# DLRM tower kernel: slot order, step plan, last-tile dot windows, hot-table split order and layer-2 PSUM banks reworked

A Trainium2 kernel in raw Bass, reviewed for correctness before it was run.

## The reference

~~~python
import numpy as np
import jax
import jax.numpy as jnp
def _softmax(x, axis=-1):
    return jax.nn.softmax(x, axis=axis)
def _gelu(x):
    return jax.nn.gelu(x, approximate=True)
def _silu(x):
    return jax.nn.silu(x)
def _sigmoid(x):
    return jax.nn.sigmoid(x)
def _layernorm(x, axis=-1, eps=1e-05):
    m = jnp.mean(x, axis=axis, keepdims=True)
    v = jnp.var(x, axis=axis, keepdims=True)
    return (x - m) / jnp.sqrt(v + eps)
def _scatter_add(tgt, idx, src, axis=0):
    return tgt.at[idx].add(src)
def _segment_sum(src, seg, n):
    return jax.ops.segment_sum(src, seg, n)
kernel_name = 'mk_dlrm_tower_d1_rec_r8_602d09'
def setup_inputs(seed: int=0):
    np.random.seed(seed)
    _w = jnp.asarray
    def _rec_inputs():
        import jax
        import jax.numpy as jnp
        _tk = jax.random.key(seed)
        dense_ctx = jax.random.normal(jax.random.fold_in(_tk, 190), (512, 16), jnp.float32)
        ids = jnp.stack([jax.random.randint(jax.random.fold_in(_tk, 200 + f), (512,), 0, v, jnp.int32) for f, v in enumerate([125000, 1000, 12500, 12500, 1250, 12500, 12500, 12500, 1250, 12500, 12500, 12500, 1000, 1000, 1250, 1000, 12500, 1000, 1250, 1000, 1000, 1000, 1000, 1000, 1000, 1000, 1000])], axis=1)
        tbl_0 = 0.05 * jax.random.normal(jax.random.fold_in(_tk, 500 + 0), (125000, 128), jnp.float32)
        tbl_1 = 0.05 * jax.random.normal(jax.random.fold_in(_tk, 500 + 1), (1000, 128), jnp.float32)
        tbl_2 = 0.05 * jax.random.normal(jax.random.fold_in(_tk, 500 + 2), (12500, 128), jnp.float32)
        tbl_3 = 0.05 * jax.random.normal(jax.random.fold_in(_tk, 500 + 3), (12500, 128), jnp.float32)
        tbl_4 = 0.05 * jax.random.normal(jax.random.fold_in(_tk, 500 + 4), (1250, 128), jnp.float32)
        tbl_5 = 0.05 * jax.random.normal(jax.random.fold_in(_tk, 500 + 5), (12500, 128), jnp.float32)
        tbl_6 = 0.05 * jax.random.normal(jax.random.fold_in(_tk, 500 + 6), (12500, 128), jnp.float32)
        tbl_7 = 0.05 * jax.random.normal(jax.random.fold_in(_tk, 500 + 7), (12500, 128), jnp.float32)
        tbl_8 = 0.05 * jax.random.normal(jax.random.fold_in(_tk, 500 + 8), (1250, 128), jnp.float32)
        tbl_9 = 0.05 * jax.random.normal(jax.random.fold_in(_tk, 500 + 9), (12500, 128), jnp.float32)
        tbl_10 = 0.05 * jax.random.normal(jax.random.fold_in(_tk, 500 + 10), (12500, 128), jnp.float32)
        tbl_11 = 0.05 * jax.random.normal(jax.random.fold_in(_tk, 500 + 11), (12500, 128), jnp.float32)
        tbl_12 = 0.05 * jax.random.normal(jax.random.fold_in(_tk, 500 + 12), (1000, 128), jnp.float32)
        tbl_13 = 0.05 * jax.random.normal(jax.random.fold_in(_tk, 500 + 13), (1000, 128), jnp.float32)
        tbl_14 = 0.05 * jax.random.normal(jax.random.fold_in(_tk, 500 + 14), (1250, 128), jnp.float32)
        tbl_15 = 0.05 * jax.random.normal(jax.random.fold_in(_tk, 500 + 15), (1000, 128), jnp.float32)
        tbl_16 = 0.05 * jax.random.normal(jax.random.fold_in(_tk, 500 + 16), (12500, 128), jnp.float32)
        tbl_17 = 0.05 * jax.random.normal(jax.random.fold_in(_tk, 500 + 17), (1000, 128), jnp.float32)
        tbl_18 = 0.05 * jax.random.normal(jax.random.fold_in(_tk, 500 + 18), (1250, 128), jnp.float32)
        tbl_19 = 0.05 * jax.random.normal(jax.random.fold_in(_tk, 500 + 19), (1000, 128), jnp.float32)
        tbl_20 = 0.05 * jax.random.normal(jax.random.fold_in(_tk, 500 + 20), (1000, 128), jnp.float32)
        tbl_21 = 0.05 * jax.random.normal(jax.random.fold_in(_tk, 500 + 21), (1000, 128), jnp.float32)
        tbl_22 = 0.05 * jax.random.normal(jax.random.fold_in(_tk, 500 + 22), (1000, 128), jnp.float32)
        tbl_23 = 0.05 * jax.random.normal(jax.random.fold_in(_tk, 500 + 23), (1000, 128), jnp.float32)
        tbl_24 = 0.05 * jax.random.normal(jax.random.fold_in(_tk, 500 + 24), (1000, 128), jnp.float32)
        tbl_25 = 0.05 * jax.random.normal(jax.random.fold_in(_tk, 500 + 25), (1000, 128), jnp.float32)
        tbl_26 = 0.05 * jax.random.normal(jax.random.fold_in(_tk, 500 + 26), (1000, 128), jnp.float32)
        _rk = jax.random.fold_in(_tk, 7)
        W_top1 = 0.0521996 * jax.random.normal(jax.random.fold_in(_tk, 801), (367, 512), jnp.float32)
        W_top2 = 0.0441942 * jax.random.normal(jax.random.fold_in(_tk, 802), (512, 256), jnp.float32)
        W_top3 = 0.0625 * jax.random.normal(jax.random.fold_in(_tk, 803), (256, 1), jnp.float32)
        b_top1 = jnp.zeros((512,), jnp.float32)
        b_top2 = jnp.zeros((256,), jnp.float32)
        return (dense_ctx, ids, tbl_0, tbl_1, tbl_2, tbl_3, tbl_4, tbl_5, tbl_6, tbl_7, tbl_8, tbl_9, tbl_10, tbl_11, tbl_12, tbl_13, tbl_14, tbl_15, tbl_16, tbl_17, tbl_18, tbl_19, tbl_20, tbl_21, tbl_22, tbl_23, tbl_24, tbl_25, tbl_26, W_top1, b_top1, W_top2, b_top2, W_top3)
    dense_ctx, ids, tbl_0, tbl_1, tbl_2, tbl_3, tbl_4, tbl_5, tbl_6, tbl_7, tbl_8, tbl_9, tbl_10, tbl_11, tbl_12, tbl_13, tbl_14, tbl_15, tbl_16, tbl_17, tbl_18, tbl_19, tbl_20, tbl_21, tbl_22, tbl_23, tbl_24, tbl_25, tbl_26, W_top1, b_top1, W_top2, b_top2, W_top3 = _rec_inputs()
    def _L0_rec_setup():
        import jax, jax.numpy as jnp
        import numpy as np
        def _tri_indices(num_feas):
            return np.array([i * num_feas + j for j in range(1, num_feas) for i in range(j)], dtype=np.int32)
        key = jax.random.key(seed)
        batch, num_feas, embed_dim = (2048, 27, 128)
        inputs = jax.random.normal(key, (batch, num_feas, embed_dim), dtype=jnp.float32)
        return {'inputs': inputs, 'num_feas': num_feas}
    _L0_rec_all = _L0_rec_setup()
    _L0_rec_in = {k: v for k, v in _L0_rec_all.items() if k in ()}
    del _L0_rec_all
    return {'dense_ctx': dense_ctx, 'ids': ids, 'tbl_0': tbl_0, 'tbl_1': tbl_1, 'tbl_2': tbl_2, 'tbl_3': tbl_3, 'tbl_4': tbl_4, 'tbl_5': tbl_5, 'tbl_6': tbl_6, 'tbl_7': tbl_7, 'tbl_8': tbl_8, 'tbl_9': tbl_9, 'tbl_10': tbl_10, 'tbl_11': tbl_11, 'tbl_12': tbl_12, 'tbl_13': tbl_13, 'tbl_14': tbl_14, 'tbl_15': tbl_15, 'tbl_16': tbl_16, 'tbl_17': tbl_17, 'tbl_18': tbl_18, 'tbl_19': tbl_19, 'tbl_20': tbl_20, 'tbl_21': tbl_21, 'tbl_22': tbl_22, 'tbl_23': tbl_23, 'tbl_24': tbl_24, 'tbl_25': tbl_25, 'tbl_26': tbl_26, 'W_top1': W_top1, 'b_top1': b_top1, 'W_top2': W_top2, 'b_top2': b_top2, 'W_top3': W_top3}
def reference(dense_ctx, ids, tbl_0, tbl_1, tbl_2, tbl_3, tbl_4, tbl_5, tbl_6, tbl_7, tbl_8, tbl_9, tbl_10, tbl_11, tbl_12, tbl_13, tbl_14, tbl_15, tbl_16, tbl_17, tbl_18, tbl_19, tbl_20, tbl_21, tbl_22, tbl_23, tbl_24, tbl_25, tbl_26, W_top1, b_top1, W_top2, b_top2, W_top3):
    import jax
    import jax.numpy as jnp
    def _L0_rec_ref(inputs, num_feas):
        import jax, jax.numpy as jnp
        import numpy as np
        def _tri_indices(num_feas):
            return np.array([i * num_feas + j for j in range(1, num_feas) for i in range(j)], dtype=np.int32)
        dot = jnp.einsum('bnd,bmd->bnm', inputs, inputs)
        idx = jnp.asarray(_tri_indices(num_feas))
        flat = dot.reshape(inputs.shape[0], num_feas * num_feas)
        return flat[:, idx]
    e = jnp.stack([tbl_0[ids[:, 0]], tbl_1[ids[:, 1]], tbl_2[ids[:, 2]], tbl_3[ids[:, 3]], tbl_4[ids[:, 4]], tbl_5[ids[:, 5]], tbl_6[ids[:, 6]], tbl_7[ids[:, 7]], tbl_8[ids[:, 8]], tbl_9[ids[:, 9]], tbl_10[ids[:, 10]], tbl_11[ids[:, 11]], tbl_12[ids[:, 12]], tbl_13[ids[:, 13]], tbl_14[ids[:, 14]], tbl_15[ids[:, 15]], tbl_16[ids[:, 16]], tbl_17[ids[:, 17]], tbl_18[ids[:, 18]], tbl_19[ids[:, 19]], tbl_20[ids[:, 20]], tbl_21[ids[:, 21]], tbl_22[ids[:, 22]], tbl_23[ids[:, 23]], tbl_24[ids[:, 24]], tbl_25[ids[:, 25]], tbl_26[ids[:, 26]]], axis=1)
    z = _L0_rec_ref(e, 27)
    z = z.reshape(z.shape[0], -1)
    h = jnp.concatenate([z, dense_ctx], axis=1)
    h = jnp.maximum(h @ W_top1 + b_top1, 0.0)
    h = jnp.maximum(h @ W_top2 + b_top2, 0.0)
    y = h @ W_top3
    return y
_drawn_inputs = setup_inputs
def setup_inputs(seed=0):
    import zlib
    import numpy as np
    out = dict(_drawn_inputs(seed))
    spreads = {'b_top1': (0.0, 0.1), 'b_top2': (0.0, 0.1)}
    factors = {}
    for name, (base, spread) in spreads.items():
        noise = np.random.default_rng([zlib.crc32(name.encode()), seed]).standard_normal(out[name].shape)
        drawn = base * np.exp(spread * noise) if base else spread * noise
        out[name] = jnp.asarray(drawn.astype(out[name].dtype))
    for name, factor in factors.items():
        out[name] = (out[name] * factor).astype(out[name].dtype)
    return out
~~~

## The kernel before

This version passed the check below.

~~~python
from contextlib import ExitStack
import numpy as np
import concourse.bass as bass
from concourse import mybir
P = 128
T = 4
B = T * P
F = 27
EARLY = 24
SLOTS = 32
DENSE = 16
H1, H2 = 512, 256
HOT = 9
CH = 8
HR = 125
BATCH = 2
RING = 5
WARM = 2
RAWS = 2
SPLITS = 2 * BATCH
PER = 4
WG = [12, 12, 8]
W = len(WG)
PITCH = 128
KT = 4
N1, N2 = H1 // P, H2 // P
V = [125000, 1000, 12500, 12500, 1250, 12500, 12500, 12500, 1250, 12500, 12500, 12500, 1000,
     1000, 1250, 1000, 12500, 1000, 1250, 1000, 1000, 1000, 1000, 1000, 1000, 1000, 1000]
HOT_F = [f for f in range(F) if V[f] == CH * HR][:HOT]
GAT_F = [f for f in range(F) if f not in HOT_F]
LATE = F - EARLY
NE = len(GAT_F) - LATE
ORDER = GAT_F[:NE] + HOT_F + GAT_F[NE:]
GG = [list(range(a, min(a + PER, NE))) for a in range(0, NE, PER)] + [list(range(EARLY, F))]
LG = len(GG) - 1
BATCHES = [list(range(a, min(a + BATCH, HOT))) for a in range(0, HOT, BATCH)]
F32 = mybir.dt.float32
F32R = mybir.dt.float32r
I32 = mybir.dt.int32
U32 = mybir.dt.uint32
ALU = mybir.AluOpType
ACT = mybir.ActivationFunctionType
def parts(k):
    return [(0, CH // 2), (CH // 2, CH)] if k < BATCH else [(0, CH)]
def pieces(k, c):
    if k < BATCH:
        return (c // (CH // 2)) * len(BATCHES[0]) + k + 1
    return 2 * len(BATCHES[0]) + k - len(BATCHES[0]) + 1
def loads(b):
    return [(k,) + parts(k)[i] for i in range(len(parts(BATCHES[b][0]))) for k in BATCHES[b]]
def plan():
    steps = []
    turns = [(t, g) for t in range(T) for g in range(len(GG))]
    arrival, due = {}, 5.0
    for t, g in turns:
        due += 1.04 * len(GG[g])
        arrival[t, g] = due
    now = 7.0
    for b in range(len(BATCHES)):
        for half in range(2):
            steps.append(("hot", b, half))
            now += 1.71 * len(BATCHES[b])
            if turns and arrival[turns[0]] < now:
                steps.append(("turn",) + turns.pop(0))
                now += 0.4
    for t in range(T - 1):
        mine = [("turn",) + turns.pop(0) for _ in range(len(turns)) if turns[0][0] <= t]
        mlp = [("l1", t - 1, 0), ("l2", t - 1, 0), ("l3", t - 1, 0)] if t else []
        if t < 2:
            steps += mine
            for w in range(W):
                steps.append(("dots", t, w))
                if mlp:
                    steps.append(mlp.pop(0))
        else:
            ahead = [x for x in mine[:-1]]
            for x in mlp:
                if ahead:
                    steps.append(ahead.pop(0))
                steps.append(x)
            steps += ahead + mine[-1:]
            steps += [("dots", t, w) for w in range(W)]
    last = [("turn",) + x for x in turns]
    mlp = [("l1", T - 2, 0), ("l2", T - 2, 0), ("l3", T - 2, 0)]
    ahead = last[:-1]
    for x in mlp:
        steps.append(ahead.pop(0))
        steps.append(x)
    steps += ahead + [("dots", T - 1, w) for w in range(W - 1)] + last[-1:]
    steps += [("dots", T - 1, W - 1), ("late", T - 1, 0)]
    steps += [("l1", T - 1, 0), ("l2", T - 1, 0), ("l3", T - 1, 0)]
    return steps
def build(nc, ids, ids_hot, dense, tables, w1, b1, w2, b2, w3, consts, take_c, out):
    steps = plan()
    turns = [(t, g) for kind, t, g in steps if kind == "turn"]
    dots = [(kind, t, w) for kind, t, w in steps if kind in ("dots", "late")]
    with ExitStack() as ctx:
        def sb(name, shape, dt=F32):
            return ctx.enter_context(nc.sbuf_tensor(name, shape, dt))
        def sem(name):
            return ctx.enter_context(nc.semaphore(name))
        ids_sb = sb("ids_sb", [P, T * F], I32)
        csb = sb("csb", [P, P + CH])
        mask = sb("mask", [P, KT - 1], I32)
        warm = sb("warm", [P, 512])
        idsb = sb("idsb", [P, 2, BATCH * B], I32)
        raw = sb("raw", [P, RAWS, CH, P])
        hi = sb("hi", [P, SPLITS, CH, P], F32R)
        lo = sb("lo", [P, SPLITS, CH, P], F32R)
        onehot = sb("onehot", [P, RING, BATCH * B], F32R)
        E = sb("E", [P, 2, len(GAT_F), P])
        eT = sb("eT", [P, B, SLOTS])
        G = sb("G", [P, T, KT, P])
        w1_sb = sb("w1_sb", [P, KT, H1])
        w2_sb = sb("w2_sb", [P, N1, H2])
        wb = sb("wb", [P, N1 + 2 * N2])
        dn = sb("dn", [P, T, DENSE])
        h1 = sb("h1", [P, N1, P])
        h2 = sb("h2", [P, N2, P])
        y = sb("y", [P, T])
        ident = csb[:, 0:P]
        ps = ctx.enter_context(nc.psum_tensor("ps", [P, 8, 512], F32))
        TURN, MLP = 6, 7
        ids_in, const_in, dense_in, w_in = sem("ids_in"), sem("const_in"), sem("dense_in"), sem("w_in")
        idsb_in = [sem(f"idsb_in{b}") for b in range(len(BATCHES))]
        piece_in = [sem(f"piece_in{i}") for i in range(sum(len(loads(b)) for b in range(len(BATCHES))))]
        gathered = {(t, g): sem(f"gathered{t}_{g}") for t in range(T) for g in range(len(GG))}
        warm_set, pads_set, late_set = sem("warm_set"), sem("pads_set"), sem("late_set")
        hi_done, lo_done = sem("hi_done"), sem("lo_done")
        onehot_done, onehot_used, hot_out = sem("onehot_done"), sem("onehot_used"), sem("hot_out")
        turn_done, turn_out = sem("turn_done"), sem("turn_out")
        dense_turned, dense_out = sem("dense_turned"), sem("dense_out")
        dots_done, base_out, dots_out = sem("dots_done"), sem("base_out"), sem("dots_out")
        l1_done, l1_out_s, l1_out_v = sem("l1_done"), sem("l1_out_s"), sem("l1_out_v")
        l2_done, l2_out_s, l2_out_v = sem("l2_done"), sem("l2_out_s"), sem("l2_out_v")
        l3_done, l3_out, stored = sem("l3_done"), sem("l3_out"), sem("stored")
        block = ctx.enter_context(nc.Block())
        def own(i, s, w, first, step, n):
            kind, t, win = dots[i]
            bank = 3 * (i % 2)
            ng, g0, pitch = (WG[win], sum(WG[:win]), PITCH) if kind == "dots" else (P // 4, 0, 4 * LATE)
            src = ps[32 * s:32 * s + 32, bank:bank + 3, :].rearrange("p k c -> p (k c)")
            src = src[:, 0:ng * pitch].rearrange("p (g c) -> p g c", c=pitch)
            a = s * w + first
            src = src[:, :, a:a + step * (n - 1) + 1:step].rearrange("p g k -> p k g")
            return src, slice(4 * g0 + s, 4 * (g0 + ng), 4), ng
        def width(t):
            return F if t < T - 1 else EARLY
        def base(copy, i, s):
            t = dots[i][1]
            for m in range(4):
                k = KT if m < LATE and width(t) == F else KT - 1
                src, cols, _ = own(i, s, width(t), EARLY // 2 + m, 4, k)
                last = copy(G[32 * m:32 * m + 32, t, 0:k, cols], src)
            return last
        def late(copy, i, quads):
            t = dots[i][1]
            for s in quads:
                for m in range(LATE):
                    src, cols, _ = own(i, s, LATE, m, 1, 1)
                    last = copy(G[32 * m:32 * m + 32, t, KT - 1:KT, cols], src)
            return last
        def l1_bank(t, n):
            return (TURN if t == T - 1 and n >= 2 else MLP)
        @block.sync
        def _(sp):
            sp.dma_start(ids_sb[:, :], ids).then_inc(ids_in, 16)
            i = 0
            for b, ks in enumerate(BATCHES):
                if b >= 2:
                    sp.wait_ge(onehot_done, CH * (b - 1))
                sp.dma_start(idsb[0:HR, b % 2, 0:len(ks) * B],
                             ids_hot[:, ks[0] * B:(ks[-1] + 1) * B].to_broadcast([HR, len(ks) * B])
                             ).then_inc(idsb_in[b], 16)
                if b == 0:
                    sp.dma_start(csb[:, :], consts).then_inc(const_in, 16)
                for k, c0, c1 in loads(b):
                    if k >= RAWS:
                        sp.wait_ge(lo_done, pieces(k - RAWS, CH - 1))
                    sp.dma_start(raw[0:HR, k % RAWS, c0:c1, :],
                                 tables[HOT_F[k]].rearrange("(p c) d -> p c d", c=CH)[:, c0:c1, :]
                                 ).then_inc(piece_in[i], 16)
                    i += 1
                if b == 0:
                    sp.dma_start(dn[:, :, :], dense.rearrange("(p t) f -> p t f", t=T)).then_inc(dense_in, 16)
                if b == 1:
                    sp.dma_start(w1_sb[:, :, :], w1).then_inc(w_in, 16)
                    sp.dma_start(w2_sb[:, :, :], w2.rearrange("(k p) n -> p k n", p=P)).then_inc(w_in, 16)
                    sp.dma_start(wb[:, 0:N1], b1).then_inc(w_in, 16)
                    sp.dma_start(wb[:, N1:N1 + N2], b2).then_inc(w_in, 16)
                    sp.dma_start(wb[:, N1 + N2:], w3).then_inc(w_in, 16)
                    sp.dma_start(mask[:, :], take_c).then_inc(w_in, 16)
            sp.wait_ge(l3_out, T)
            sp.dma_start(out.rearrange("(p t) f -> p (t f)", t=T), y[:, :]).then_inc(stored, 16)
            sp.wait_ge(stored, 16)
        @block.gpsimd
        def _(pool):
            pool.memset(warm[:, :], 0.0).then_inc(warm_set, 1)
            pool.wait_ge(ids_in, 16)
            for t in range(T):
                for g, slots in enumerate(GG):
                    if t >= 2:
                        pool.wait_ge(turn_done, turns.index((t - 2, g)) + 1)
                    for slot in slots:
                        f = ORDER[slot]
                        pool.indirect_dma_start(
                            out=E[:, t % 2, GAT_F.index(f), :], out_offset=None, in_=tables[f],
                            in_offset=bass.IndirectOffsetOnAxis(
                                ap=ids_sb[:, t * F + f:t * F + f + 1].bitcast(U32), axis=0),
                        ).then_inc(gathered[t, g], 16)
        @block.tensor
        def _(pe):
            def hot(b, half):
                if half == 0 and b >= 2:
                    pe.wait_ge(hot_out, BATCH * (b - 1))
                for c in range(half * CH // 2, (half + 1) * CH // 2):
                    u = CH * b + c
                    pe.wait_ge(onehot_done, u + 1)
                    for j, k in enumerate(BATCHES[b]):
                        if c % (CH // 2) == 0:
                            pe.wait_ge(hi_done, pieces(k, c))
                            pe.wait_ge(lo_done, pieces(k, c))
                        cols = onehot[0:HR, u % RING, j * B:(j + 1) * B]
                        bank = (BATCH * b + j) % 4
                        pe.matmul(ps[:, bank, :], hi[0:HR, k % SPLITS, c, :], cols,
                                  start=(c == 0), stop=False)
                        mm = pe.matmul(ps[:, bank, :], lo[0:HR, k % SPLITS, c, :], cols,
                                       start=False, stop=(c == CH - 1))
                    mm.then_inc(onehot_used, 1)
            def turn(t, g):
                i = turns.index((t, g))
                pe.wait_ge(gathered[t, g], 16 * len(GG[g]))
                if i == 0:
                    pe.wait_ge(dense_out, 1)
                else:
                    pe.wait_ge(turn_out, i)
                for q, slot in enumerate(GG[g]):
                    mm = pe.transpose(ps[:, TURN, q * P:(q + 1) * P],
                                      E[:, t % 2, GAT_F.index(ORDER[slot]), :], ident)
                mm.then_inc(turn_done, 1)
            def window(kind, t, w):
                i = dots.index((kind, t, w))
                if kind == "late":
                    pe.wait_ge(turn_out, turns.index((t, LG)) + 1)
                elif w == 0:
                    pe.wait_ge(turn_out, turns.index((t, LG if t < T - 1 else LG - 1)) + 1)
                    if t == 0:
                        pe.wait_ge(pads_set, 1)
                        pe.wait_ge(hot_out, HOT)
                    if t == T - 1:
                        pe.wait_ge(late_set, 1)
                if i >= 2:
                    pe.wait_ge(dots_out, i - 1)
                bank = 3 * (i % 2)
                ng, g0 = (WG[w], sum(WG[:w])) if kind == "dots" else (P // 4, 0)
                f0, f1 = (0, width(t)) if kind == "dots" else (EARLY, F)
                pitch = PITCH if kind == "dots" else 4 * LATE
                for g in range(ng):
                    c0 = t * P + 4 * (g0 + g)
                    at = g * pitch
                    mm = pe.matmul(ps[:, bank + at // 512, at % 512:at % 512 + 4 * (f1 - f0)],
                                   eT[:, c0:c0 + 4, :].rearrange("p s f -> p (s f)"),
                                   eT[:, c0:c0 + 4, f0:f1], start=True, stop=True)
                mm.then_inc(dots_done, 1)
            def layer1(t):
                split = t == T - 1
                if t == 0:
                    pe.wait_ge(w_in, 96)
                else:
                    pe.wait_ge(l3_out, t)
                if split:
                    pe.wait_ge(turn_out, len(turns))
                pe.wait_ge(dots_out, dots.index(("dots", t, W - 1)) + 1)
                for k in range(KT):
                    if split and k == KT - 1:
                        pe.wait_ge(dots_out, len(dots))
                    r = P if k < KT - 1 else 96 + DENSE
                    for n in range(N1):
                        first = k == 0 and n in ((0, 2) if split else (0,))
                        mm = pe.matmul(ps[:, l1_bank(t, n), n * P:(n + 1) * P],
                                       w1_sb[0:r, k, n * P:(n + 1) * P], G[0:r, t, k, :],
                                       start=first, stop=(k == KT - 1), skip_group_check=True)
                        if k == KT - 1 and n % 2:
                            mm.then_inc(l1_done, 1)
            def layer2(t):
                for k in range(N1):
                    if t == T - 1 and k >= 2:
                        pe.wait_ge(l1_out_v, 1)
                    else:
                        pe.wait_ge(l1_out_s, N1 * t + k + 1 if t == T - 1 else N1 * (t + 1))
                    for n in range(N2):
                        bank = (2 if t == T - 1 else 0)
                        mm = pe.matmul(ps[:, bank + n if t == T - 1 else MLP, n * P:(n + 1) * P],
                                       w2_sb[:, k, n * P:(n + 1) * P], h1[:, k, :],
                                       start=(k == 0 and (n == 0 or t == T - 1)), stop=(k == N1 - 1),
                                       skip_group_check=True)
                mm.then_inc(l2_done, 1)
            def layer3(t):
                pe.wait_ge(l2_out_s, t + 1)
                if t == T - 1:
                    pe.wait_ge(l2_out_v, 1)
                for k in range(N2):
                    mm = pe.matmul(ps[:, MLP, 0:1], h2[:, k, :], wb[:, N1 + N2 + k:N1 + N2 + k + 1],
                                   start=(k == 0), stop=(k == N2 - 1))
                mm.then_inc(l3_done, 1)
            pe.wait_ge(warm_set, 1)
            for _ in range(WARM):
                pe.matmul(ps[:, MLP, :], warm[:, 0:P], warm[:, :], start=True, stop=True)
            pe.wait_ge(const_in, 16)
            for n, (kind, a, b) in enumerate(steps):
                if kind == "hot":
                    hot(a, b)
                elif kind == "turn":
                    turn(a, b)
                elif kind in ("dots", "late"):
                    window(kind, a, b)
                elif kind == "l1":
                    layer1(a)
                elif kind == "l2":
                    layer2(a)
                else:
                    layer3(a)
                if n == 0:
                    pe.wait_ge(dense_in, 16)
                    for t in range(T):
                        mm = pe.transpose(ps[0:DENSE, TURN, t * P:(t + 1) * P], dn[:, t, :], ident)
                    mm.then_inc(dense_turned, 1)
        @block.vector
        def _(dve):
            def low(k, c0, c1):
                dve.wait_ge(hi_done, pieces(k, c0))
                if k >= SPLITS:
                    dve.wait_ge(onehot_used, CH * ((k - SPLITS) // BATCH + 1))
                dve.tensor_tensor(lo[0:HR, k % SPLITS, c0:c1, :], raw[0:HR, k % RAWS, c0:c1, :],
                                  hi[0:HR, k % SPLITS, c0:c1, :].bitcast(F32), ALU.subtract
                                  ).then_inc(lo_done, 1)
            def columns(b, c):
                u, n = CH * b + c, len(BATCHES[b]) * B
                if c == 0:
                    dve.wait_ge(idsb_in[b], 16)
                if u >= RING:
                    dve.wait_ge(onehot_used, u - RING + 1)
                dve.tensor_scalar(onehot[0:HR, u % RING, 0:n], idsb[0:HR, b % 2, 0:n],
                                  csb[0:HR, P + c:P + c + 1], None, ALU.is_equal
                                  ).then_inc(onehot_done, 1)
            dve.memset(eT[:, (T - 1) * P:, EARLY:F], 0.0).then_inc(late_set, 1)
            dve.memset(eT[:, :, F:SLOTS], 0.0).then_inc(pads_set, 1)
            dve.wait_ge(const_in, 16)
            for b in range(len(BATCHES)):
                nxt = loads(b + 1) if b + 1 < len(BATCHES) else []
                mine = loads(0) if b == 0 else []
                for c in range(CH):
                    columns(b, c)
                    for _ in range(2):
                        if mine and c in (1, 3):
                            low(*mine.pop(0))
                    if nxt and c in ((5, 7) if b == 0 else (2, 5)):
                        low(*nxt.pop(0))
            for i, (kind, t, w) in enumerate(dots):
                if kind == "dots":
                    if i == 0:
                        dve.wait_ge(w_in, 96)
                    for s in range(4):
                        dve.wait_ge(base_out, 4 * i + s + 1)
                        for m in range(4):
                            src, cols, ng = own(i, s, width(t), m, 4, KT - 1)
                            op = dve.copy_predicated(
                                G[32 * m:32 * m + 32, t, 0:KT - 1, cols],
                                mask[32 * m:32 * m + 32, :].unsqueeze(2).to_broadcast([32, KT - 1, ng]), src)
                    op.then_inc(dots_out, 1)
                else:
                    dve.wait_ge(dots_done, i + 1)
                    late(lambda d, s: dve.tensor_copy(d, s), i, (0, 1))
                    dve.wait_ge(base_out, 4 * i + 1)
                    dve.engine_nop().then_inc(dots_out, 1)
            dve.wait_ge(l1_done, 2 * T)
            for k in (2, 3):
                op = dve.tensor_scalar(h1[:, k, :], ps[:, l1_bank(T - 1, k), k * P:(k + 1) * P],
                                       wb[:, k:k + 1], 0.0, ALU.add, ALU.max)
            op.then_inc(l1_out_v, 1)
            dve.wait_ge(l2_done, T)
            dve.tensor_scalar(h2[:, 1, :], ps[:, 3, P:2 * P], wb[:, N1 + 1:N1 + 2], 0.0,
                              ALU.add, ALU.max).then_inc(l2_out_v, 1)
        @block.scalar
        def _(act):
            def high(i, k, c0, c1):
                act.wait_ge(piece_in[i], 16)
                if k >= SPLITS:
                    act.wait_ge(onehot_used, CH * ((k - SPLITS) // BATCH + 1))
                act.copy(hi[0:HR, k % SPLITS, c0:c1, :], raw[0:HR, k % RAWS, c0:c1, :]).then_inc(hi_done, 1)
            high_todo = [x for b in range(len(BATCHES)) for x in loads(b)]
            n_high = 0
            for _ in range(len(loads(0))):
                high(n_high, *high_todo[n_high])
                n_high += 1
            for n, (kind, a, b) in enumerate(steps):
                if n == 1:
                    act.wait_ge(dense_turned, 1)
                    act.copy(G[96:96 + DENSE, :, KT - 1, :],
                             ps[0:DENSE, TURN, :].rearrange("p (t b) -> p t b", t=T)).then_inc(dense_out, 1)
                if kind == "hot":
                    if n_high < len(high_todo):
                        high(n_high, *high_todo[n_high])
                        n_high += 1
                    if b == 1:
                        act.wait_ge(onehot_used, CH * (a + 1))
                        for j, k in enumerate(BATCHES[a]):
                            act.copy(eT[:, :, NE + k], ps[:, (BATCH * a + j) % 4, :]).then_inc(hot_out, 1)
                elif kind == "turn":
                    s0, ns = GG[b][0], len(GG[b])
                    act.wait_ge(turn_done, turns.index((a, b)) + 1)
                    if (a, b) == (T - 1, LG):
                        act.wait_ge(dots_done, dots.index(("dots", T - 1, W - 1)) + 1)
                    act.copy(eT[:, a * P:(a + 1) * P, s0:s0 + ns],
                             ps[:, TURN, 0:ns * P].rearrange("p (f b) -> p b f", f=ns)).then_inc(turn_out, 1)
                elif kind == "dots":
                    i = dots.index((kind, a, b))
                    act.wait_ge(dots_done, i + 1)
                    for s in range(4):
                        base(lambda d, x: act.copy(d, x), i, s).then_inc(base_out, 1)
                elif kind == "late":
                    i = dots.index((kind, a, b))
                    act.wait_ge(dots_done, i + 1)
                    late(lambda d, x: act.copy(d, x), i, (2, 3)).then_inc(base_out, 1)
                elif kind == "l1":
                    act.wait_ge(l1_done, 2 * (a + 1) if a < T - 1 else 2 * a + 1)
                    for k in range(N1 if a < T - 1 else 2):
                        act.activation(h1[:, k, :], ps[:, l1_bank(a, k), k * P:(k + 1) * P], ACT.Relu,
                                       bias=wb[:, k:k + 1]).then_inc(l1_out_s, 1)
                elif kind == "l2":
                    act.wait_ge(l2_done, a + 1)
                    for k in range(N2 if a < T - 1 else 1):
                        op = act.activation(h2[:, k, :], ps[:, MLP if a < T - 1 else 2 + k, k * P:(k + 1) * P],
                                            ACT.Relu, bias=wb[:, N1 + k:N1 + k + 1])
                    op.then_inc(l2_out_s, 1)
                else:
                    act.wait_ge(l3_done, a + 1)
                    act.copy(y[:, a:a + 1], ps[:, MLP, 0:1]).then_inc(l3_out, 1)
def first_layer_rows():
    rows = np.full((P, KT), -1)
    def put(column, slot, m, k):
        a, b = sorted((ORDER[column], ORDER[slot]))
        rows[32 * m + slot, k] = b * (b - 1) // 2 + a
    half = EARLY // 2
    for c in range(half):
        m, k = c % 4, c // 4
        for d in range(1, half + 1):
            put(c, (c + d) % EARLY, m, k)
        for d in range(1, half):
            put(c + half, (c + half + d) % EARLY, m, k)
    for m in range(LATE):
        for slot in range(EARLY + m):
            put(EARLY + m, slot, m, KT - 1)
    for d in range(DENSE):
        rows[96 + d, KT - 1] = F * (F - 1) // 2 + d
    assert sorted(rows[rows >= 0]) == list(range(F * (F - 1) // 2 + DENSE))
    return rows
def column_mask():
    mask = np.zeros((P, KT - 1), np.int32)
    for c in range(EARLY // 2):
        mask[32 * (c % 4) + c + 1:32 * (c % 4) + c + EARLY // 2 + 1, c // 4] = 1
    return mask
def kernel(**inputs):
    import concourse.bacc as bacc
    from concourse.bass_utils import run_bass_kernel_spmd
    W1 = np.asarray(inputs["W_top1"])
    rows = first_layer_rows()
    w1 = np.zeros((P, KT, H1), W1.dtype)
    w1[rows >= 0] = W1[rows[rows >= 0]]
    ids = np.asarray(inputs["ids"])
    consts = np.concatenate([np.eye(P), CH * np.arange(P)[:, None] + np.arange(CH)], 1).astype(np.float32)
    arrays = {
        "ids": ids.reshape(P, T * F),
        "ids_hot": ids.reshape(P, T, F)[:, :, HOT_F].transpose(2, 1, 0).reshape(1, HOT * B),
        "dense": inputs["dense_ctx"],
        "w1": w1,
        "b1": np.asarray(inputs["b_top1"]).reshape(N1, P).T,
        "w2": inputs["W_top2"],
        "b2": np.asarray(inputs["b_top2"]).reshape(N2, P).T,
        "w3": np.asarray(inputs["W_top3"]).reshape(N2, P).T,
        "consts": consts,
        "mask": column_mask(),
    }
    for f in range(F):
        arrays[f"tbl_{f}"] = inputs[f"tbl_{f}"]
    nc = bacc.Bacc("TRN2", target_bir_lowering=False, num_devices=1)
    aps = {}
    for name in arrays:
        a = arrays[name] = np.ascontiguousarray(arrays[name])
        aps[name] = nc.dram_tensor(f"in_{name}", a.shape, mybir.dt.from_np(a.dtype), kind="ExternalInput").ap()
    out = nc.dram_tensor("out", (B, 1), F32, kind="ExternalOutput").ap()
    build(nc, aps["ids"], aps["ids_hot"], aps["dense"], [aps[f"tbl_{f}"] for f in range(F)], aps["w1"],
          aps["b1"], aps["w2"], aps["b2"], aps["w3"], aps["consts"], aps["mask"], out)
    r = run_bass_kernel_spmd(nc, [{f"in_{n}": a for n, a in arrays.items()}], core_ids=[0])
    return r.results[0]["out"]
~~~

## The change

The special path for the last batch tile, in which three gathered features arrived late and got their own window, is removed. All gathered features now take slots 0–17 and the one-hot features slots 18–26, so every tile runs the same three dot windows. The step plan becomes one loop over tiles. ScalarE makes both high parts of the next batch at the first half of a hot batch, VectorE makes the low parts a little earlier, and the last tile's second layer moves to PSUM banks 4 and 5.

~~~diff
--- before.py
+++ after.py
@@ -5,17 +5,18 @@
 P = 128
 T = 4
 B = T * P
 F = 27
-EARLY = 24
+PAIRED = 24
 SLOTS = 32
 DENSE = 16
 H1, H2 = 512, 256
 HOT = 9
 CH = 8
 HR = 125
 BATCH = 2
 RING = 5
+TOGETHER = 2
 WARM = 2
 RAWS = 2
 SPLITS = 2 * BATCH
 PER = 4
@@ -27,13 +28,12 @@
 V = [125000, 1000, 12500, 12500, 1250, 12500, 12500, 12500, 1250, 12500, 12500, 12500, 1000,
      1000, 1250, 1000, 12500, 1000, 1250, 1000, 1000, 1000, 1000, 1000, 1000, 1000, 1000]
 HOT_F = [f for f in range(F) if V[f] == CH * HR][:HOT]
 GAT_F = [f for f in range(F) if f not in HOT_F]
-LATE = F - EARLY
-NE = len(GAT_F) - LATE
-ORDER = GAT_F[:NE] + HOT_F + GAT_F[NE:]
-GG = [list(range(a, min(a + PER, NE))) for a in range(0, NE, PER)] + [list(range(EARLY, F))]
-LG = len(GG) - 1
+SINGLE = F - PAIRED
+ORDER = GAT_F + HOT_F
+NG = len(GAT_F)
+GG = [list(range(a, min(a + PER, NG))) for a in range(0, NG, PER)]
 BATCHES = [list(range(a, min(a + BATCH, HOT))) for a in range(0, HOT, BATCH)]
 F32 = mybir.dt.float32
 F32R = mybir.dt.float32r
 I32 = mybir.dt.int32
@@ -62,39 +62,27 @@
             now += 1.71 * len(BATCHES[b])
             if turns and arrival[turns[0]] < now:
                 steps.append(("turn",) + turns.pop(0))
                 now += 0.4
-    for t in range(T - 1):
+    for t in range(T + 1):
         mine = [("turn",) + turns.pop(0) for _ in range(len(turns)) if turns[0][0] <= t]
         mlp = [("l1", t - 1, 0), ("l2", t - 1, 0), ("l3", t - 1, 0)] if t else []
-        if t < 2:
+        windows = [("dots", t, w) for w in range(W)] if t < T else []
+        if t < TOGETHER:
             steps += mine
-            for w in range(W):
-                steps.append(("dots", t, w))
-                if mlp:
-                    steps.append(mlp.pop(0))
+            while windows or mlp:
+                steps += windows[:1] + mlp[:1]
+                windows, mlp = windows[1:], mlp[1:]
         else:
-            ahead = [x for x in mine[:-1]]
-            for x in mlp:
-                if ahead:
-                    steps.append(ahead.pop(0))
-                steps.append(x)
-            steps += ahead + mine[-1:]
-            steps += [("dots", t, w) for w in range(W)]
-    last = [("turn",) + x for x in turns]
-    mlp = [("l1", T - 2, 0), ("l2", T - 2, 0), ("l3", T - 2, 0)]
-    ahead = last[:-1]
-    for x in mlp:
-        steps.append(ahead.pop(0))
-        steps.append(x)
-    steps += ahead + [("dots", T - 1, w) for w in range(W - 1)] + last[-1:]
-    steps += [("dots", T - 1, W - 1), ("late", T - 1, 0)]
-    steps += [("l1", T - 1, 0), ("l2", T - 1, 0), ("l3", T - 1, 0)]
+            while len(mine) > 1 or mlp:
+                steps += (mine[:1] if len(mine) > 1 else []) + mlp[:1]
+                mine, mlp = (mine[1:] if len(mine) > 1 else mine), mlp[1:]
+            steps += mine + windows
     return steps
 def build(nc, ids, ids_hot, dense, tables, w1, b1, w2, b2, w3, consts, take_c, out):
     steps = plan()
     turns = [(t, g) for kind, t, g in steps if kind == "turn"]
-    dots = [(kind, t, w) for kind, t, w in steps if kind in ("dots", "late")]
+    dots = [(t, w) for kind, t, w in steps if kind == "dots"]
     with ExitStack() as ctx:
         def sb(name, shape, dt=F32):
             return ctx.enter_context(nc.sbuf_tensor(name, shape, dt))
         def sem(name):
@@ -124,9 +112,9 @@
         ids_in, const_in, dense_in, w_in = sem("ids_in"), sem("const_in"), sem("dense_in"), sem("w_in")
         idsb_in = [sem(f"idsb_in{b}") for b in range(len(BATCHES))]
         piece_in = [sem(f"piece_in{i}") for i in range(sum(len(loads(b)) for b in range(len(BATCHES))))]
         gathered = {(t, g): sem(f"gathered{t}_{g}") for t in range(T) for g in range(len(GG))}
-        warm_set, pads_set, late_set = sem("warm_set"), sem("pads_set"), sem("late_set")
+        warm_set, pads_set = sem("warm_set"), sem("pads_set")
         hi_done, lo_done = sem("hi_done"), sem("lo_done")
         onehot_done, onehot_used, hot_out = sem("onehot_done"), sem("onehot_used"), sem("hot_out")
         turn_done, turn_out = sem("turn_done"), sem("turn_out")
         dense_turned, dense_out = sem("dense_turned"), sem("dense_out")
@@ -134,35 +122,20 @@
         l1_done, l1_out_s, l1_out_v = sem("l1_done"), sem("l1_out_s"), sem("l1_out_v")
         l2_done, l2_out_s, l2_out_v = sem("l2_done"), sem("l2_out_s"), sem("l2_out_v")
         l3_done, l3_out, stored = sem("l3_done"), sem("l3_out"), sem("stored")
         block = ctx.enter_context(nc.Block())
-        def own(i, s, w, first, step, n):
-            kind, t, win = dots[i]
-            bank = 3 * (i % 2)
-            ng, g0, pitch = (WG[win], sum(WG[:win]), PITCH) if kind == "dots" else (P // 4, 0, 4 * LATE)
-            src = ps[32 * s:32 * s + 32, bank:bank + 3, :].rearrange("p k c -> p (k c)")
-            src = src[:, 0:ng * pitch].rearrange("p (g c) -> p g c", c=pitch)
-            a = s * w + first
-            src = src[:, :, a:a + step * (n - 1) + 1:step].rearrange("p g k -> p k g")
+        def own(i, s, first, k):
+            w = dots[i][1]
+            ng, g0 = WG[w], sum(WG[:w])
+            src = ps[32 * s:32 * s + 32, 3 * (i % 2):3 * (i % 2) + 3, :].rearrange("p k c -> p (k c)")
+            src = src[:, 0:ng * PITCH].rearrange("p (g c) -> p g c", c=PITCH)
+            a = s * F + first
+            src = src[:, :, a:a + 4 * (k - 1) + 1:4].rearrange("p g k -> p k g")
             return src, slice(4 * g0 + s, 4 * (g0 + ng), 4), ng
-        def width(t):
-            return F if t < T - 1 else EARLY
-        def base(copy, i, s):
-            t = dots[i][1]
-            for m in range(4):
-                k = KT if m < LATE and width(t) == F else KT - 1
-                src, cols, _ = own(i, s, width(t), EARLY // 2 + m, 4, k)
-                last = copy(G[32 * m:32 * m + 32, t, 0:k, cols], src)
-            return last
-        def late(copy, i, quads):
-            t = dots[i][1]
-            for s in quads:
-                for m in range(LATE):
-                    src, cols, _ = own(i, s, LATE, m, 1, 1)
-                    last = copy(G[32 * m:32 * m + 32, t, KT - 1:KT, cols], src)
-            return last
         def l1_bank(t, n):
-            return (TURN if t == T - 1 and n >= 2 else MLP)
+            return TURN if t == T - 1 and n >= 2 else MLP
+        def l2_bank(t, n):
+            return 4 + n if t == T - 1 else MLP
         @block.sync
         def _(sp):
             sp.dma_start(ids_sb[:, :], ids).then_inc(ids_in, 16)
             i = 0
@@ -237,31 +210,23 @@
                 for q, slot in enumerate(GG[g]):
                     mm = pe.transpose(ps[:, TURN, q * P:(q + 1) * P],
                                       E[:, t % 2, GAT_F.index(ORDER[slot]), :], ident)
                 mm.then_inc(turn_done, 1)
-            def window(kind, t, w):
-                i = dots.index((kind, t, w))
-                if kind == "late":
-                    pe.wait_ge(turn_out, turns.index((t, LG)) + 1)
-                elif w == 0:
-                    pe.wait_ge(turn_out, turns.index((t, LG if t < T - 1 else LG - 1)) + 1)
+            def window(t, w):
+                i = dots.index((t, w))
+                if w == 0:
+                    pe.wait_ge(turn_out, turns.index((t, len(GG) - 1)) + 1)
                     if t == 0:
                         pe.wait_ge(pads_set, 1)
                         pe.wait_ge(hot_out, HOT)
-                    if t == T - 1:
-                        pe.wait_ge(late_set, 1)
                 if i >= 2:
                     pe.wait_ge(dots_out, i - 1)
-                bank = 3 * (i % 2)
-                ng, g0 = (WG[w], sum(WG[:w])) if kind == "dots" else (P // 4, 0)
-                f0, f1 = (0, width(t)) if kind == "dots" else (EARLY, F)
-                pitch = PITCH if kind == "dots" else 4 * LATE
-                for g in range(ng):
-                    c0 = t * P + 4 * (g0 + g)
-                    at = g * pitch
-                    mm = pe.matmul(ps[:, bank + at // 512, at % 512:at % 512 + 4 * (f1 - f0)],
+                for g in range(WG[w]):
+                    c0 = t * P + 4 * (sum(WG[:w]) + g)
+                    at = (g % 4) * PITCH
+                    mm = pe.matmul(ps[:, 3 * (i % 2) + g // 4, at:at + 4 * F],
                                    eT[:, c0:c0 + 4, :].rearrange("p s f -> p (s f)"),
-                                   eT[:, c0:c0 + 4, f0:f1], start=True, stop=True)
+                                   eT[:, c0:c0 + 4, 0:F], start=True, stop=True)
                 mm.then_inc(dots_done, 1)
             def layer1(t):
                 split = t == T - 1
                 if t == 0:
@@ -269,12 +234,10 @@
                 else:
                     pe.wait_ge(l3_out, t)
                 if split:
                     pe.wait_ge(turn_out, len(turns))
-                pe.wait_ge(dots_out, dots.index(("dots", t, W - 1)) + 1)
+                pe.wait_ge(dots_out, dots.index((t, W - 1)) + 1)
                 for k in range(KT):
-                    if split and k == KT - 1:
-                        pe.wait_ge(dots_out, len(dots))
                     r = P if k < KT - 1 else 96 + DENSE
                     for n in range(N1):
                         first = k == 0 and n in ((0, 2) if split else (0,))
                         mm = pe.matmul(ps[:, l1_bank(t, n), n * P:(n + 1) * P],
@@ -288,10 +251,9 @@
                         pe.wait_ge(l1_out_v, 1)
                     else:
                         pe.wait_ge(l1_out_s, N1 * t + k + 1 if t == T - 1 else N1 * (t + 1))
                     for n in range(N2):
-                        bank = (2 if t == T - 1 else 0)
-                        mm = pe.matmul(ps[:, bank + n if t == T - 1 else MLP, n * P:(n + 1) * P],
+                        mm = pe.matmul(ps[:, l2_bank(t, n), n * P:(n + 1) * P],
                                        w2_sb[:, k, n * P:(n + 1) * P], h1[:, k, :],
                                        start=(k == 0 and (n == 0 or t == T - 1)), stop=(k == N1 - 1),
                                        skip_group_check=True)
                 mm.then_inc(l2_done, 1)
@@ -311,10 +273,10 @@
                 if kind == "hot":
                     hot(a, b)
                 elif kind == "turn":
                     turn(a, b)
-                elif kind in ("dots", "late"):
-                    window(kind, a, b)
+                elif kind == "dots":
+                    window(a, b)
                 elif kind == "l1":
                     layer1(a)
                 elif kind == "l2":
                     layer2(a)
@@ -342,96 +304,84 @@
                     dve.wait_ge(onehot_used, u - RING + 1)
                 dve.tensor_scalar(onehot[0:HR, u % RING, 0:n], idsb[0:HR, b % 2, 0:n],
                                   csb[0:HR, P + c:P + c + 1], None, ALU.is_equal
                                   ).then_inc(onehot_done, 1)
-            dve.memset(eT[:, (T - 1) * P:, EARLY:F], 0.0).then_inc(late_set, 1)
             dve.memset(eT[:, :, F:SLOTS], 0.0).then_inc(pads_set, 1)
             dve.wait_ge(const_in, 16)
             for b in range(len(BATCHES)):
-                nxt = loads(b + 1) if b + 1 < len(BATCHES) else []
                 mine = loads(0) if b == 0 else []
+                following = loads(b + 1) if b + 1 < len(BATCHES) else []
                 for c in range(CH):
                     columns(b, c)
-                    for _ in range(2):
-                        if mine and c in (1, 3):
-                            low(*mine.pop(0))
-                    if nxt and c in ((5, 7) if b == 0 else (2, 5)):
-                        low(*nxt.pop(0))
-            for i, (kind, t, w) in enumerate(dots):
-                if kind == "dots":
-                    if i == 0:
-                        dve.wait_ge(w_in, 96)
-                    for s in range(4):
-                        dve.wait_ge(base_out, 4 * i + s + 1)
-                        for m in range(4):
-                            src, cols, ng = own(i, s, width(t), m, 4, KT - 1)
-                            op = dve.copy_predicated(
-                                G[32 * m:32 * m + 32, t, 0:KT - 1, cols],
-                                mask[32 * m:32 * m + 32, :].unsqueeze(2).to_broadcast([32, KT - 1, ng]), src)
-                    op.then_inc(dots_out, 1)
-                else:
-                    dve.wait_ge(dots_done, i + 1)
-                    late(lambda d, s: dve.tensor_copy(d, s), i, (0, 1))
-                    dve.wait_ge(base_out, 4 * i + 1)
-                    dve.engine_nop().then_inc(dots_out, 1)
+                    while mine and c in (0, 3) and len(mine) > (len(loads(0)) // 2 if c == 0 else 0):
+                        low(*mine.pop(0))
+                    if following and c in (5, 6) if b == 0 else following and c in (2, 5):
+                        low(*following.pop(0))
+            dve.wait_ge(w_in, 96)
+            for i, (t, w) in enumerate(dots):
+                for s in range(4):
+                    dve.wait_ge(base_out, 4 * i + s + 1)
+                    for m in range(4):
+                        src, cols, ng = own(i, s, m, KT - 1)
+                        op = dve.copy_predicated(
+                            G[32 * m:32 * m + 32, t, 0:KT - 1, cols],
+                            mask[32 * m:32 * m + 32, :].unsqueeze(2).to_broadcast([32, KT - 1, ng]), src)
+                op.then_inc(dots_out, 1)
             dve.wait_ge(l1_done, 2 * T)
             for k in (2, 3):
                 op = dve.tensor_scalar(h1[:, k, :], ps[:, l1_bank(T - 1, k), k * P:(k + 1) * P],
                                        wb[:, k:k + 1], 0.0, ALU.add, ALU.max)
             op.then_inc(l1_out_v, 1)
             dve.wait_ge(l2_done, T)
-            dve.tensor_scalar(h2[:, 1, :], ps[:, 3, P:2 * P], wb[:, N1 + 1:N1 + 2], 0.0,
+            dve.tensor_scalar(h2[:, 1, :], ps[:, l2_bank(T - 1, 1), P:2 * P], wb[:, N1 + 1:N1 + 2], 0.0,
                               ALU.add, ALU.max).then_inc(l2_out_v, 1)
         @block.scalar
         def _(act):
             def high(i, k, c0, c1):
                 act.wait_ge(piece_in[i], 16)
                 if k >= SPLITS:
                     act.wait_ge(onehot_used, CH * ((k - SPLITS) // BATCH + 1))
                 act.copy(hi[0:HR, k % SPLITS, c0:c1, :], raw[0:HR, k % RAWS, c0:c1, :]).then_inc(hi_done, 1)
-            high_todo = [x for b in range(len(BATCHES)) for x in loads(b)]
-            n_high = 0
-            for _ in range(len(loads(0))):
-                high(n_high, *high_todo[n_high])
-                n_high += 1
+            following = list(enumerate(x for b in range(len(BATCHES)) for x in loads(b)))
+            for _ in loads(0):
+                i, x = following.pop(0)
+                high(i, *x)
             for n, (kind, a, b) in enumerate(steps):
                 if n == 1:
                     act.wait_ge(dense_turned, 1)
                     act.copy(G[96:96 + DENSE, :, KT - 1, :],
                              ps[0:DENSE, TURN, :].rearrange("p (t b) -> p t b", t=T)).then_inc(dense_out, 1)
                 if kind == "hot":
-                    if n_high < len(high_todo):
-                        high(n_high, *high_todo[n_high])
-                        n_high += 1
+                    for _ in range(BATCH if b == 0 else 0):
+                        if following:
+                            i, x = following.pop(0)
+                            high(i, *x)
                     if b == 1:
                         act.wait_ge(onehot_used, CH * (a + 1))
                         for j, k in enumerate(BATCHES[a]):
-                            act.copy(eT[:, :, NE + k], ps[:, (BATCH * a + j) % 4, :]).then_inc(hot_out, 1)
+                            act.copy(eT[:, :, NG + k], ps[:, (BATCH * a + j) % 4, :]).then_inc(hot_out, 1)
                 elif kind == "turn":
                     s0, ns = GG[b][0], len(GG[b])
                     act.wait_ge(turn_done, turns.index((a, b)) + 1)
-                    if (a, b) == (T - 1, LG):
-                        act.wait_ge(dots_done, dots.index(("dots", T - 1, W - 1)) + 1)
                     act.copy(eT[:, a * P:(a + 1) * P, s0:s0 + ns],
                              ps[:, TURN, 0:ns * P].rearrange("p (f b) -> p b f", f=ns)).then_inc(turn_out, 1)
                 elif kind == "dots":
-                    i = dots.index((kind, a, b))
+                    i = dots.index((a, b))
                     act.wait_ge(dots_done, i + 1)
                     for s in range(4):
-                        base(lambda d, x: act.copy(d, x), i, s).then_inc(base_out, 1)
-                elif kind == "late":
-                    i = dots.index((kind, a, b))
-                    act.wait_ge(dots_done, i + 1)
-                    late(lambda d, x: act.copy(d, x), i, (2, 3)).then_inc(base_out, 1)
+                        for m in range(4):
+                            src, cols, _ = own(i, s, PAIRED // 2 + m, KT if m < SINGLE else KT - 1)
+                            op = act.copy(G[32 * m:32 * m + 32, a, 0:src.shape[1], cols], src)
+                        op.then_inc(base_out, 1)
                 elif kind == "l1":
                     act.wait_ge(l1_done, 2 * (a + 1) if a < T - 1 else 2 * a + 1)
                     for k in range(N1 if a < T - 1 else 2):
                         act.activation(h1[:, k, :], ps[:, l1_bank(a, k), k * P:(k + 1) * P], ACT.Relu,
                                        bias=wb[:, k:k + 1]).then_inc(l1_out_s, 1)
                 elif kind == "l2":
                     act.wait_ge(l2_done, a + 1)
                     for k in range(N2 if a < T - 1 else 1):
-                        op = act.activation(h2[:, k, :], ps[:, MLP if a < T - 1 else 2 + k, k * P:(k + 1) * P],
+                        op = act.activation(h2[:, k, :], ps[:, l2_bank(a, k), k * P:(k + 1) * P],
                                             ACT.Relu, bias=wb[:, N1 + k:N1 + k + 1])
                     op.then_inc(l2_out_s, 1)
                 else:
                     act.wait_ge(l3_done, a + 1)
@@ -440,26 +390,26 @@
     rows = np.full((P, KT), -1)
     def put(column, slot, m, k):
         a, b = sorted((ORDER[column], ORDER[slot]))
         rows[32 * m + slot, k] = b * (b - 1) // 2 + a
-    half = EARLY // 2
+    half = PAIRED // 2
     for c in range(half):
         m, k = c % 4, c // 4
         for d in range(1, half + 1):
-            put(c, (c + d) % EARLY, m, k)
+            put(c, (c + d) % PAIRED, m, k)
         for d in range(1, half):
-            put(c + half, (c + half + d) % EARLY, m, k)
-    for m in range(LATE):
-        for slot in range(EARLY + m):
-            put(EARLY + m, slot, m, KT - 1)
+            put(c + half, (c + half + d) % PAIRED, m, k)
+    for m in range(SINGLE):
+        for slot in range(PAIRED + m):
+            put(PAIRED + m, slot, m, KT - 1)
     for d in range(DENSE):
         rows[96 + d, KT - 1] = F * (F - 1) // 2 + d
     assert sorted(rows[rows >= 0]) == list(range(F * (F - 1) // 2 + DENSE))
     return rows
 def column_mask():
     mask = np.zeros((P, KT - 1), np.int32)
-    for c in range(EARLY // 2):
-        mask[32 * (c % 4) + c + 1:32 * (c % 4) + c + EARLY // 2 + 1, c // 4] = 1
+    for c in range(PAIRED // 2):
+        mask[32 * (c % 4) + c + 1:32 * (c % 4) + c + PAIRED // 2 + 1, c // 4] = 1
     return mask
 def kernel(**inputs):
     import concourse.bacc as bacc
     from concourse.bass_utils import run_bass_kernel_spmd
~~~

## The check

The check is the build for the chip, then a run in the instruction-level simulator with its race detector on. The run must end, and the outputs must be finite and agree with the reference within bounds. The ways it can end:

A. it passes
B. a data race: two accesses to the same memory (SBUF, PSUM or DRAM) that nothing orders, a PSUM bank conflict among them
C. a semaphore race: a wait that different increments can meet, or an increment or clear that is not ordered with a wait and can change what the wait sees
D. deadlock or hang: instructions wait on each other for ever, whether the build finds the cycle, the simulator stops, or the run times out
E. NaN or inf turns up in an output or on the way
F. wrong values: finite, but they differ from the reference by more than the check allows
G. a read of memory that was never written or still holds another tile's data, or an access out of bounds
H. the build refuses the kernel: no space, an operand or instruction that the hardware rules do not allow, or a check of the builder such as low-precision accumulation
I. the chip stops the program with an error

## The review, before the run

**Plan.** `GAT_F` has 18 entries, so `GG` has sizes 4, 4, 4, 4, 2. The arrival estimate puts turns (0,0) to (1,3) into the hot phase, with `steps[1]` = turn (0,0). Tile 0 then adds its three windows. Tile 1 adds turn (1,4) and interleaves its windows with layers 1–3 of tile 0. Tiles 2 and 3 interleave turns with the previous tile's layers, and t = 4 adds only the last tile's layers. That gives 20 turns and 12 windows. The popping comprehension never indexes an empty list, because each trip pops at most one.

**Hot split, the place that deserves the least trust.** ScalarE now runs `high` for k=2 and k=3 at step 0, before the dense copy that `turn(0,0)` needs.
- Those loads wait for `lo_done` 3 and 4. VectorE supplies both at c=3, before any `onehot_used` wait (u ≥ 5).
- The low parts at c=0 give `lo_done` 2, which is what PE's first half asks for. PE therefore reaches the dense transposes without waiting on k=2 or k=3.
- VectorE's `low(2)` at c=5 and `low(3)` at c=6 need `hi_done` 5 and 6, which wait on nothing PE has yet to do.
- Batch 1: `high(4)` and `high(5)` need `onehot_used` 8, `onehot_done` 8 (the SP gate) and `lo_done` 5 and 6. All are met before ScalarE reaches hot(1,0). VectorE stalls at c=2 on `hi_done` 7 and is released there.
- Batches 2 and 3 repeat this with 16 and 24. k=8 is the eleventh piece, and `if following` covers the shortage. No cycle was found.

**Split buffers.** `pieces` still matches issue order (1–4, then 5–11). A raw slot is rewritten only after `lo_done`, which implies `high` has read it. A hi or lo slot is rewritten only after `onehot_used` of its batch. The conditional `following and c in (5, 6) if b == 0 else ...` parses as intended.

**eT.** Turns write slots 0–17, hot copies write `NG + k` = 18–26, and the pad memset writes 27–31. Window (0,0) waits for `hot_out` 9, `pads_set` and the tile's last turn. The removed `late_set` memset has no remaining reader or waiter.

**Windows.** `at = (g % 4) * PITCH` with bank `g // 4` equals the former address, and 108 columns fit the pitch. `own` reads at most column 81+26 = 107. For m < 3 the fourth column is 24+m, so `G[0:96, t, 3, :]` is fully written for every tile. Dense fills rows 96–111, and layer 1 reads 112 rows. There is no unwritten read.

**Banks 0–5.** Window i waits for `dots_out` ≥ i−1, which frees its bank set. VectorE reads quadrant s only after `base_out` 4i+s+1, while ScalarE is on a later quadrant or the other bank set. This respects the PSUM page's bank × quadrant rule in the Trainium skill.

**Layer 2 of the last tile.** `l2_bank` gives banks 4 and 5. Window 11 uses banks 3 and 4, and window 9 used bank 5. Layer 1 waits for `dots_out` 12, which follows all ScalarE and VectorE reads, so PE may overwrite. ScalarE reads bank 4 columns 0–127 and VectorE bank 5 columns 128–255, matching the writes. Each bank has its own `start`.

**Layers 1 and 3.** TURN is reused after `turn_out` 20. `l1_done` reaches 8, with ScalarE waiting for 7 and VectorE for 8. `l1_out_s` reaches 14, and PE's waits are 13 and 14. After tile 0's layer 1, MLP is rewritten only after `l3_out`, `l1_out_s` or `l2_out_s`.

**Gathers.** Each (t, g) semaphore collects 16 per DMA and is awaited in full. E reuse is gated by `turn_done` of tile t−2.

**Weights.** Twelve column pairs with 23 rows give 276, the singles give 24+25+26 = 75, and dense gives 16, total 367. The assertion confirms this. Mask and base copies agree with `put`, and `ORDER` drives both gathers and weight rows.

**Build.** SBUF shapes are unchanged, one semaphore is gone, and no removed name survives. Numerics change only in summation order.

A 93%, B 2%, C 1%, D 2%, E 0%, F 1%, G 0%, H 1%, I 0%.

Forecast: A

## The result

The version passed the check.

## Why

The check passed, so no race, cycle or bad value showed on the run. The reasons below come from the code. No run with one part left out is shown; the earlier version passed with a different plan. All the slips below are not run.

**High parts made half a batch earlier.** At each `("hot", b, 0)` step ScalarE now runs up to `BATCH` calls of `high`. The tables are k = 2b+2 and 2b+3.
- At step 0 these are k=2 and k=3. `if k >= SPLITS` skips the `onehot_used` wait, and their loads need `lo_done` 3 and 4. VectorE gives both at c=3, where `columns` has not yet begun to wait on `onehot_used`.
- PE's first half batch needs only pieces 1 and 2, and the `dn` load sits earlier on the SP queue. So PE turns the dense tile, and ScalarE reaches the copy that raises `dense_out`.
- For b ≥ 1 the wait is `onehot_used` ≥ 8b. ScalarE already waited for that count at step `("hot", b-1, 1)`, through `act.wait_ge(onehot_used, CH * (a + 1))`.
- One more `high` at step 0 would be k=4, which needs `onehot_used` 8. In PE's order, `turn(0,0)` comes before `hot(0,1)`. PE would stop in `turn(0,0)` on `dense_out`, which ScalarE raises only after that `high`; ScalarE would wait for the uses of `hot(0,1)`. That is a deadlock.

**Low parts.** `low(2)` and `low(3)` stand after `columns` at c=5 and c=6. They need `hi_done` 5 and 6, which ScalarE gives at step 0. In later batches VectorE can wait at c=2 for the next high part. By then every one-hot column of the batch before has been issued, so PE can finish that batch and raise the count that ScalarE needs.

**Slots.** `ORDER = GAT_F + HOT_F` fixes 18 gathered and 9 one-hot slots. The hot copy writes `eT[:, :, NG + k]`, turns write slots 0–17, and `first_layer_rows` reads the same `ORDER`. An offset left at the old 15 would put hot features in gathered slots 15–17, where later turns overwrite them, and leave slots 24–26 unwritten.

**Full windows for the last tile.** Window 0 of each tile waits for that tile's last turn, `turns.index((t, len(GG) - 1)) + 1`. This makes the removed `late_set` zeroing unnecessary. `KT if m < SINGLE else KT - 1` fills column block 3 for m = 0, 1, 2 only. With m = 3 included, the dense rows at partition 96 would be overwritten.

**Layer-2 banks.** The last tile uses banks 4 and 5. Layer 1 has waited for `dots_out` 12, and VectorE raises that count after ScalarE's and its own reads of all windows. `l2_bank` serves PE, ScalarE and VectorE alike. A literal `3` left in VectorE's final read would have taken finite window data, and older hot-table sums between the windows' columns, instead of the layer-2 sum. `5 + n` would have put one output in bank 6 while VectorE may still read the layer-1 results there, a conflict in one bank.

**Plan.** The plan yields 20 turns and 12 windows, in tile order, so `dots` and `turns` indices match the counts that `dots_out` and `turn_out` reach.

**Not settled.** The pass does not show the margin of the output error, or whether the new order is faster. It cannot tell which of these waits was ever actually reached late.

## On a chip

The PSUM page of the Trainium skill says that two engines on one bank and quadrant at once raise a collision error and spoil data. The code keeps them apart by semaphores for the banks traced here, so no such collision is expected, but nothing shown runs this on a chip. Real DMA and engine timing, and so the value of the hand-set arrival estimates in `plan`, stays open.

## The review in hindsight

The forecast was right. The deciding step was to take the reordered `high` and `low` calls as the least trusted place and to check them with counts. It set `lo_done` 3 and 4 at c=3 against the loads of k=2 and k=3, and `lo_done` 2 at c=0 against PE's need of pieces 1 and 2, which shows that PE reaches the dense transposes without k=2 or k=3.

It then repeated the count for the later batches (8, 16, 24). The claim that `lo_done` 5 and 6 are met before ScalarE reaches `hot(1,0)` holds. `low(3)` at c=6 stands before `columns(0, 7)`, which PE must use before `onehot_used` can reach 8.

The bank check was equally concrete: window 11 on banks 3 and 4, window 9 on bank 5, and `dots_out` 12 ahead of layer 2.

One sentence is slightly loose. VectorE "stalls at c=2 on `hi_done` 7" should read that it may stall there, since that depends on when VectorE gets there, when the piece arrives and when ScalarE reaches `high(4)`. The conclusion does not rest on it.

## What to carry to other kernels

When a producer's work is moved earlier in an engine's in-order stream, write down the count it waits for at its new place. Check that the engine raising that count does not first need something later in the moved stream. When a special path is removed or a bank is renumbered, follow the slot order, weight permutation, masks and bank numbers to every engine that uses them. The PSUM page's rule of bank and quadrant is one to apply when an output moves to a bank that other engines read.
